# A change to a kernel

A Trainium2 kernel in Tile. Each change is traced through the code before it is run; then its result is given, and at the end why.

## The kernel

This version passes the check below. Parts that the changes do not touch are left out, as marked.

~~~python
from contextlib import ExitStack
import concourse.bass as bass
import concourse.tile as tile
from concourse import mybir
from concourse._compat import with_exitstack
from concourse.masks import make_identity
F32 = mybir.dt.float32
AF = mybir.ActivationFunctionType
ALU = mybir.AluOpType
AX = mybir.AxisListType
PSUM = bass.MemoryType.PSUM
P = 128
# ... lines 13 to 18 stand in the diff
    ctx: ExitStack,
    tc: tile.TileContext,
    x: bass.AP,
    W_in: bass.AP,
    conv_w: bass.AP,
    conv_b: bass.AP,
    dt_bias: bass.AP,
    A_log: bass.AP,
    D: bass.AP,
    gate_w: bass.AP,
    W_out: bass.AP,
    block_w: bass.AP,
    final_w: bass.AP,
    ffn_w: bass.AP,
    router_w: bass.AP,
    sw1: bass.AP,
    sb1: bass.AP,
    sw2: bass.AP,
    sb2: bass.AP,
    ew1: bass.AP,
    eb1: bass.AP,
    ew2: bass.AP,
    eb2: bass.AP,
    c: bass.AP,
    wmod: bass.AP,
    out: bass.AP,
):
    nc = tc.nc
    B, L, DM = x.shape
    NL, _, NPROJ = W_in.shape
    DI = W_out.shape[1]
    NH = D.shape[1]
    E, _, FH = ew1.shape
    NC = L // Q
    NB = DI // P
    NX = NB + 2
    KT = conv_w.shape[2]
    HB = P // HD
# ... lines 57 to 62 stand in the diff
    norm = ctx.enter_context(tc.tile_pool(name="norm", bufs=2))
    cT = const.tile([P, B], F32, name="cT")
    wm = const.tile([P, 6 * DM], F32, name="wm")
    bw = const.tile([P, NL], F32, name="bw")
    gw = const.tile([P, NL, NB], F32, name="gw")
    cw = const.tile([P, NL, NX, KT], F32, name="cw")
    cbias = const.tile([P, NL, NX], F32, name="cbias")
    dtb = const.tile([P, NL, NH], F32, name="dtb")
    negA = const.tile([P, NL, NH], F32, name="negA")
    Dch = const.tile([P, NL, NB], F32, name="Dch")
    fw = const.tile([P, DM], F32, name="fw")
    nw = const.tile([P, 1], F32, name="nw")
    hs = {}
    with nc.allow_non_contiguous_dma(reason="small parameters, laid out once"):
        nc.scalar.dma_start(cT, c.rearrange("b d -> d b"))
        nc.scalar.dma_start(wm, wmod)
        nc.gpsimd.dma_start(bw, block_w.rearrange("l p -> p l"))
        nc.gpsimd.dma_start(cw, conv_w.rearrange("l (k p) t -> p l k t", p=P))
        nc.gpsimd.dma_start(cbias, conv_b.rearrange("l (k p) -> p l k", p=P))
    ident = const.tile([P, P], F32, name="ident")
    make_identity(nc, ident)
    ones = const.tile([P, P], F32, name="ones")
    nc.gpsimd.memset(ones, 1.0)
    upto = const.tile([P, P], F32, name="upto")
# ... lines 87 to 92 stand in the diff
    nc.scalar.activation(sc, cT, AF.Silu)
    scb = const.tile([P, B, P], F32, name="scb")
    nc.vector.tensor_copy(scb, sc.unsqueeze(2).to_broadcast([P, B, P]))
    with nc.allow_non_contiguous_dma(reason="small parameters, laid out once"):
        nc.gpsimd.dma_start(
            dtb.rearrange("p l h -> p (l h)"),
# ... lines 99 to 110 left out
        nc.gpsimd.dma_start(fw, final_w.partition_broadcast(P))
        nc.gpsimd.dma_start(nw, ffn_w.unsqueeze(1))
    def step(gen):
        return gen is not None and next(gen, gen) is not gen
    def finish(gen):
        while step(gen):
            pass
# ... lines 118 to 123 stand in the diff
        rs = small.tile([P, NC], F32, tag="rs", name=f"rs{name}")
        for s in range(NC):
            nc.vector.bn_stats(st[:, s, :], xt[:, s, :])
        for s in range(NC):
            nc.vector.bn_aggr(mv[:, s, :], st[:, s, :])
        yield
        rsqrt(rs, mv[:, :, 1], 1.0, 1e-5)
        yield
        for s in range(NC):
            nc.vector.tensor_scalar(
                ht[:, s, :], xt[:, s, :], mv[:, s, 0:1], rs[:, s : s + 1], ALU.subtract, ALU.mult
            )
        nc.vector.tensor_mul(ht, ht, scale.unsqueeze(1).to_broadcast([P, NC, DM]))
        nc.vector.tensor_add(ht, ht, shift.unsqueeze(1).to_broadcast([P, NC, DM]))
        yield
# ... lines 139 to 147 stand in the diff
        yield
        hn = norm.tile([P, NC, DM], F32, tag="hn", name=f"hn{name}")
        for s in range(NC):
            nc.scalar.activation(hn[:, s, :], ht[:, s, :], AF.Copy, scale=rs[:, s : s + 1])
        for _ in range(rest):
            yield
        pt = bank(f"pt{name}")
        for s in range(NC):
            nc.tensor.transpose(pt[:, s * P : (s + 1) * P], hn[:, s, :], ident)
        hT = pool.tile([P, L], F32, tag="hT", name=f"hT{name}")
# ... lines 158 to 181 stand in the diff
        Wi, Wo, dg = {}, {}, {}
        hT, sz, xbc, px, pz = {}, {}, {}, {}, {}
        vs, us, rr, ww, dts, aa, pcs, cums, edec, dtd, crow, ecum = ({} for _ in range(12))
        dV, Ms, xTs, xds, xes, pg, py, st, gs, sqs, po = ({} for _ in range(11))
        def load_weights(l):
            Wi[l] = wp.tile([P, NPROJ], F32, tag="Wi", name=f"Wi{l}")
            nc.sync.dma_start(Wi[l], W_in[l])
            Wo[l] = wp.tile([P, NB, DM], F32, tag="Wo", name=f"Wo{l}")
            nc.sync.dma_start(Wo[l], W_out[l].rearrange("(k p) m -> p k m", p=P))
        def scale_weights(l):
            dg[l] = wp.tile([P, NB, P], F32, tag="dg", name=f"dg{l}")
            for k in range(NB):
# ... lines 194 to 205 stand in the diff
            hs[b] = ht
            yield from layernorm_mod(xt, md[:, 1, :], md[:, 0, :], ht, f"A{b}")
            yield from rms_transposed(b, 1e-5, bw[:, 0:1], f"A{b}", pbank, htp)
            hT[b] = hTs.pop(b)
        def renorm(u):
            l, b = divmod(u, B)
            yield from rms_transposed(b, 1e-5, bw[:, l + 1 : l + 2], f"_{u}", pbank, htp, NC - 2)
            hT[u + B] = hTs.pop(b)
        def project_x(v, k):
            l = v // B
            px[v, k] = pbank(f"px{v}_{k}")
            c0 = DI + k * P
            nc.tensor.matmul(px[v, k][:, :L], Wi[l][:, c0 : c0 + P], hT[v], start=True, stop=True)
        def project_z(v):
            l = v // B
            for k in range(NB):
                pz[v, k] = pbank(f"pz{v}_{k}")
                nc.tensor.matmul(pz[v, k][:, :L], Wi[l][:, k * P : (k + 1) * P], hT[v], start=True, stop=True)
        def conv_first(v, k):
# ... lines 225 to 227 left out
            nc.scalar.activation(
# ... lines 229 to 231 left out
                bias=cbias[:, l, k : k + 1],
                scale=cw[:, l, k, KT - 1 : KT],
# ... lines 234 to 244 left out
        def silu(v):
            sz[v] = szp.tile([P, NB, L], F32, tag="sz", name=f"sz{v}")
            for k in range(NB):
                nc.scalar.activation(sz[v][:, k, :], pz.pop((v, k))[:, :L], AF.Silu)
            nc.scalar.activation(xbc[v], xbc[v], AF.Silu)
        def project_dt(v):
            l = v // B
            g, bi = divmod(v, GROUP)
            pp = pbank(f"pdt{v}")
            for s in range(NC):
                nc.tensor.matmul(
                    pp[:, s * NH : (s + 1) * NH], hT[v][:, s * P : (s + 1) * P], Wi[l][:, DT0:], start=True, stop=True
                )
            if bi == 0:
                vs[g] = grp.tile([P, GROUP, n], F32, tag="v", name=f"v{g}")
            nc.vector.tensor_add(
                vs[g][:, bi, :].rearrange("p (s h) -> p s h", h=NH),
                pp[:, :n].rearrange("p (s h) -> p s h", h=NH),
# ... lines 263 to 269 stand in the diff
            m = GROUP * n
# ... lines 271 to 278 stand in the diff
            nc.vector.tensor_mul(r, q[:, 1, :], rec)
            nc.vector.tensor_mul(q[:, 2, :], q[:, 1, :], rec)
            nc.vector.scalar_tensor_tensor(w, q[:, 2, :], 0.25, r, ALU.mult, ALU.mult)
        def softplus_c(g):
            m = GROUP * n
            w = ww[g]
            u = pbank(f"spc{g}")[:, :m]
            nc.vector.tensor_scalar(u, w, 1.0 / 15, 1.0 / 13, ALU.mult, ALU.add)
            nc.vector.tensor_mul(u, u, w)
            for k in range(5, 2, -1):
                to = us[g] if k == 3 else u
                nc.vector.scalar_tensor_tensor(to, u, 1.0 / (2 * k + 1), w, ALU.add, ALU.mult)
        def softplus_d(g):
            l = g * GROUP // B
            m = GROUP * n
            r, w, v = rr.pop(g), ww.pop(g), vs.pop(g).rearrange("p g n -> p (g n)")
            u = pbank(f"spd{g}")[:, :m]
# ... lines 296 to 315 left out
        def sums_b(g):
            m = GROUP * n
            pc = pcs.pop(g)
            cums[g] = grp.tile([P, m], F32, tag="cum", name=f"cum{g}")
# ... lines 320 to 335 left out
        def decay_rows(i):
            u, s, g, h0 = where(i)
            dV[i] = df.tile([P, NH, Q], F32, tag="dV", name=f"dV{i}")
# ... lines 339 to 353 left out
        def decay_mask(i):
            nc.gpsimd.affine_select(
                out=dV[i],
                in_=dV[i],
                pattern=[[0, NH], [1, Q]],
                compare_op=ALU.is_ge,
                fill=-200.0,
                base=0,
                channel_multiplier=-1,
# ... lines 363 to 368 left out
        def transposes(i):
# ... lines 370 to 372 left out
            pt = psX.tile([P, 512], F32, tag="x", name=f"ptx{i}")
            for k in range(w // P):
                nc.tensor.transpose(pt[:, k * P : (k + 1) * P], xbc[u][:, k, t], ident)
            xTs[i] = w3.tile([P, DI + P], F32, tag="xT", name=f"xT{i}")
            nc.scalar.copy(xTs[i][:, :w], pt[:, :w])
        def weigh(i):
            u, s, g, h0 = where(i)
            xv = xTs[i][:, :DI].rearrange("p (h d) -> p h d", d=HD)
            xds[i] = w3.tile([P, NH, HD], F32, tag="xd", name=f"xd{i}")
            nc.gpsimd.tensor_mul(xds[i], xv, dts[g][:, h0 : h0 + NH].unsqueeze(2).to_broadcast([P, NH, HD]))
            if s < NC - 1:
                xes[i] = wk.tile([P, NH, HD], F32, tag="xe", name=f"xe{i}")
                nc.gpsimd.tensor_mul(
                    xes[i], xv, dtd[g][:, h0 : h0 + NH].unsqueeze(2).to_broadcast([P, NH, HD])
                )
        def gram(i):
            u, s, g, h0 = where(i)
            t = item_slice(i)
# ... lines 391 to 398 stand in the diff
            py[i] = psY.tile([P, 2 * NB, Q], F32, tag="y", name=f"py{i}")
            if s:
                for k in range(NB):
                    nc.tensor.matmul(
                        py[i][:, k, :],
                        st[i - 1][:, k * P : (k + 1) * P],
                        xbc[u][:, NB + 1, t],
# ... lines 406 to 409 left out
            if s < NC - 1:
                nc.tensor.matmul(
                    py[i][:, NB:, :],
                    xTs[i][:, DI:],
                    xes.pop(i).rearrange("p h d -> p (h d)"),
                    start=(s == 0),
                    stop=True,
                    skip_group_check=True,
                )
            xTs.pop(i)
        def state_decay(i):
# ... lines 421 to 427 stand in the diff
                    st[i - 1].rearrange("p (h d) -> p h d", d=HD),
                    edec[g][:, 1, h0 : h0 + NH].unsqueeze(2).to_broadcast([P, NH, HD]),
                )
        def state_next(i):
            u, s, g, h0 = where(i)
            if s:
                nc.vector.tensor_mul(py[i][:, :NB, :], py[i][:, :NB, :], ecum[u][:, :, s - 1, :])
            if s == NC - 1:
                return
            new = py[i][:, NB:, :].rearrange("p k q -> p (k q)")
            if s == 0:
                nc.scalar.copy(st[i], new)
            else:
                nc.vector.tensor_add(st[i], st[i], new)
        def chunk_out(i):
            u, s, g, h0 = where(i)
            l = u // B
            t = item_slice(i)
            xd, M = xds.pop(i), Ms.pop(i)
            for k in range(NB):
# ... lines 448 to 455 left out
                for j in range(HB):
                    h = k * HB + j
                    nc.tensor.matmul(
                        py[i][j * HD : (j + 1) * HD, k, :],
                        xd[:, h, :],
                        M[:, h, :],
                        start=False,
                        stop=True,
                        skip_group_check=True,
# ... lines 465 to 471 stand in the diff
            nc.scalar.activation(sqs[i], gs[i], AF.Square)
        def project_out(i):
            l = i // NC // B
            g, sq = gs.pop(i), sqs.pop(i)
            pp = psO.tile([P, 512], F32, tag="o", name=f"po{i}")
            for k in range(NB):
                nc.tensor.matmul(pp[:, DM : DM + 1], sq[:, k, :], ones[:, 0:1], start=(k == 0), stop=(k == NB - 1))
            for k in range(NB):
                nc.tensor.matmul(pp[:, :DM], g[:, k, :], Wo[l][:, k, :], start=(k == 0), stop=(k == NB - 1))
            po[i] = pp
        def out_scale(i):
            rs = small.tile([P, 1], F32, tag="rg", name=f"rg{i}")
            nc.vector.tensor_scalar(rs, po[i][:, DM : DM + 1], 1.0 / DI, 1e-5, ALU.mult, ALU.add)
            nc.gpsimd.tensor_tensor(rs, rs, mhalf[:, 0:1], ALU.pow)
            po[i] = po[i], rs
        def out_add(i):
            pp, rs = po.pop(i)
            b, s = i // NC % B, i % NC
            nc.vector.scalar_tensor_tensor(hs[b][:, s, :], pp[:, :DM], rs, hs[b][:, s, :], ALU.mult, ALU.add)
        def item(i):
            return 0 <= i < NI
        def unit(v):
            return 0 <= v < U
        def group_stages(p, stages):
            for stage, late in stages:
                q, r = divmod(p - late, NC)
                if r == 0 and unit(q) and q % GROUP == GROUP - 1:
                    stage(q // GROUP)
        actx.enter_context(tc.manual_schedule())
# ... lines 501 to 506 stand in the diff
            if (p + 2 * NC) % (NC * B) == 0 and unit(p // NC + 2):
                load_weights((p // NC + 2) // B)
            if p % (NC * B) == NC and unit(v):
                scale_weights(v // B)
            if p == NC:
                nc.scalar.activation(negA, negA, AF.Exp)
                nc.scalar.mul(negA, negA, -1.0)
            if (p + EARLY) % NC == 0 and 0 <= (p + EARLY) // NC < B:
                gens[(p + EARLY) // NC] = enter((p + EARLY) // NC)
            if t % NC == 3 and unit(t // NC - 1) and t // NC - 1 + B < U:
                gens[t // NC - 1 + B] = renorm(t // NC - 1)
# ... lines 518 to 553 left out
            if unit(vc):
                conv_tap(vc, jc, 2)
                conv_tap(vc, jc, 3)
                px.pop((vc, jc))
            for key in list(gens):
                if not step(gens[key]):
                    del gens[key]
            if j == 1 and unit(v):
                project_dt(v)
            group_stages(p, ((softplus_a, 2), (softplus_b, 3), (softplus_c, 5), (softplus_d, 6), (sums_b, 7)))
            if unit(v):
                project_x(v, j)
                conv_first(v, j)
            if j == 0 and unit(v - 1):
# ... lines 568 to 726 stand in the diff
    "L0_attn_conv_w",
    "L0_attn_conv_b",
    "L0_attn_dt_bias",
    "L0_attn_A_log",
    "L0_attn_D",
# ... lines 732 to 748 left out
def kernel(**inputs):
# ... lines 750 to 756 left out
    for name in _INS:
        a = _np.ascontiguousarray(inputs[name])
        arrays[f"in_{name}_dram"] = a
        args.append(
            nc.dram_tensor(f"in_{name}_dram", a.shape, _mybir.dt.from_np(a.dtype), kind="ExternalInput").ap()
        )
    shape = inputs["L0_attn_x"].shape
    args.append(nc.dram_tensor("out_0_dram", shape, _mybir.dt.float32, kind="ExternalOutput").ap())
# ... lines 765 to 768 left out
~~~

## The check

Each version is built for the chip and then run in the instruction-level simulator with its race detector on. The run must end, and the outputs must be finite and agree with the reference within bounds. A version can fail by a data race, a semaphore race, a deadlock, NaN or inf, wrong values, a read of memory that it has not written, or a refusal by the build. The simulator fills memory that was never written with NaN and refuses most reads of bytes that still belong to an earlier tile. Tile gives a tile its slot at its first write; tiles of one tag take their slots in the order in which the code first writes them, while other ready work may be reordered; a deadlock over slots is found when the kernel is built.

## Change 1, to the kernel above

~~~diff
--- before.py
+++ after.py
@@ -13,6 +13,7 @@
 Q = 128
 HD = 32
 GROUP = 2
+TT = 256
 LEAD = 4
 @with_exitstack
 def adaln_mamba_moe(
@@ -57,6 +58,10 @@
     FK = FH // P
     DT0 = NPROJ - NH
     E1 = E + 1
+    T = B * L
+    ER = T
+    NT = (2 * T + E * (TT - 1)) // TT
+    RW = DM + 2
     const = ctx.enter_context(tc.tile_pool(name="const", bufs=1))
     stay = ctx.enter_context(tc.tile_pool(name="stay", bufs=B))
     small = ctx.enter_context(tc.tile_pool(name="small", bufs=4))
@@ -87,6 +92,7 @@
     nc.gpsimd.affine_select(
         out=upto, in_=ones, pattern=[[1, P]], compare_op=ALU.is_ge, fill=0.0, base=0, channel_multiplier=-1
     )
+    unread = const.tile([P, DM], F32, name="unread")
     mhalf = const.tile([P, NC], F32, name="mhalf")
     nc.gpsimd.memset(mhalf, -0.5)
     sc = const.tile([P, B], F32, name="sc")
@@ -118,6 +124,9 @@
     def rsqrt(dst, src, scale, eps):
         nc.gpsimd.tensor_scalar(dst, src, scale, eps, ALU.mult, ALU.add)
         nc.gpsimd.tensor_tensor(dst, dst, mhalf[:, : dst.shape[1]], ALU.pow)
+    def squares(ht, ss):
+        for s in range(NC):
+            nc.scalar.activation(unread, ht[:, s, :], AF.Square, accum_out=ss[:, s : s + 1])
     def layernorm_mod(xt, scale, shift, ht, name):
         st = small.tile([P, NC, 6], F32, tag="st", name=f"st{name}")
         mv = small.tile([P, NC, 2], F32, tag="mv", name=f"mv{name}")
@@ -139,9 +148,7 @@
     def rms_transposed(b, eps, wcol, name, bank, pool, rest=1):
         ht = hs[b]
         ss = small.tile([P, NC], F32, tag="ss", name=f"ss{name}")
-        sq = norm.tile([P, NC, DM], F32, tag="hn", name=f"sqh{name}")
-        for s in range(NC):
-            nc.scalar.activation(sq[:, s, :], ht[:, s, :], AF.Square, accum_out=ss[:, s : s + 1])
+        squares(ht, ss)
         yield
         rs = small.tile([P, NC], F32, tag="rs", name=f"rr{name}")
         rsqrt(rs, ss, 1.0 / DM, eps)
@@ -158,24 +165,194 @@
         nc.scalar.activation(hT, pt[:, :L], AF.Copy, scale=wcol)
         hTs[b] = hT
     hTs = {}
+    fp = ctx.enter_context(tc.tile_pool(name="fp", bufs=1))
+    fx = ctx.enter_context(tc.tile_pool(name="fx", bufs=B))
+    frow = ctx.enter_context(tc.tile_pool(name="frow", bufs=3))
+    f1 = ctx.enter_context(tc.tile_pool(name="f1", bufs=1))
+    f2 = ctx.enter_context(tc.tile_pool(name="f2", bufs=2))
+    lists = ctx.enter_context(tc.tile_pool(name="lists", bufs=1, space=bass.MemoryType.DRAM))
+    rwT = fp.tile([P, E], F32, name="rwT")
+    b1 = fp.tile([P, E1, FK], F32, name="b1")
+    between = fp.tile([1, 1], F32, name="between")
+    b2 = fp.tile([E1, DM], F32, name="b2")
+    w1s = fp.tile([P, FH], F32, name="w1s")
+    w2s = fp.tile([P, FK, DM], F32, name="w2s")
+    rank = fp.tile([P, E], F32, name="rank")
+    below = fp.tile([P, P], F32, name="below")
+    base = fp.tile([P, NC, E], F32, name="base")
+    tok = fp.tile([P, NC], F32, name="tok")
+    blank = fp.tile([P, 2, RW], F32, name="blank")
+    taken = [fp.tile([P, E], F32, name="cum0")]
+    xg = lists.tile([E * ER + TT, RW], F32, name="xg")
+    yg = lists.tile([2 * T + TT, DM], F32, name="yg")
+    def prepare_experts():
+        with nc.allow_non_contiguous_dma(reason="small parameters, laid out once"):
+            nc.sync.dma_start(rwT, router_w.rearrange("e d -> d e"))
+            nc.sync.dma_start(b1[:, :E, :], eb1.rearrange("e (k p) -> p e k", p=P))
+            nc.sync.dma_start(b1[:, E, :], sb1.rearrange("(k p) -> p k", p=P))
+        nc.sync.dma_start(b2[:E, :], eb2)
+        nc.sync.dma_start(b2[E:, :], sb2.unsqueeze(0))
+        nc.sync.dma_start(w1s, sw1)
+        nc.sync.dma_start(w2s, sw2.rearrange("(k p) o -> p k o", p=P))
+        for e in range(E):
+            nc.gpsimd.memset(rank[:, e : e + 1], float(E - e))
+            nc.gpsimd.memset(base[:, :, e], float(e * ER))
+        nc.gpsimd.memset(taken[0], 0.0)
+        nc.gpsimd.memset(blank, 0.0)
+        exact = dict(allow_small_or_imprecise_dtypes=True)
+        yield
+        nc.gpsimd.tensor_sub(below, upto, ident)
+        nc.gpsimd.iota(tok, pattern=[[1, NC]], base=0, channel_multiplier=NC, **exact)
+        nc.gpsimd.iota(blank[:, :, DM + 1], pattern=[[1, 2]], base=2 * T, channel_multiplier=2, **exact)
+        for e in range(E + 1):
+            yield
+            n = ER if e < E else TT
+            nc.sync.dma_start(
+                xg[e * ER : e * ER + n, :].rearrange("(n p s) w -> p n (s w)", p=P, s=2),
+                blank.rearrange("p s w -> p (s w)").unsqueeze(1).to_broadcast([P, n // TT, 2 * RW]),
+            )
+        yield
+    gbs, xs, shared_in, scatters, late = {}, {}, {}, [], {}
+    def rejoin(b):
+        pm = pbank(f"pmF{b}")
+        nc.tensor.matmul(pm[:, : 4 * DM], scb[:, b, :], wm[:, 2 * DM :], start=True, stop=True)
+        pv = pm[:, : 4 * DM].rearrange("p (k d) -> p k d", d=DM)
+        gates = pv[:, 0:4:3, :]
+        yield
+        h = hs[b]
+        md = norm.tile([P, 2, DM], F32, tag="md", name=f"mdF{b}")
+        mag = f1.tile([P, 2, DM], F32, tag="mag", name=f"mag{b}")
+        sgn = f1.tile([P, 2, DM], F32, tag="sgn", name=f"sgn{b}")
+        nc.scalar.activation(mag, gates, AF.Abs)
+        nc.scalar.copy(md[:, 0, :], pv[:, 1, :])
+        nc.scalar.activation(md[:, 1, :], pv[:, 2, :], AF.Copy, bias=1.0)
+        ss = small.tile([P, NC], F32, tag="ss", name=f"ssF{b}")
+        squares(h, ss)
+        yield
+        nc.vector.tensor_scalar(sgn, gates, 0.0, 2.0, ALU.is_ge, ALU.mult)
+        nc.vector.tensor_scalar_max(mag, mag, 0.25)
+        gb = fx.tile([P, DM], F32, tag="gb", name=f"gb{b}")
+        gbs[b] = gb
+        ga = f1.tile([P, DM], F32, tag="ga", name=f"ga{b}")
+        nc.vector.scalar_tensor_tensor(ga, sgn[:, 0, :], -1.0, mag[:, 0, :], ALU.add, ALU.mult)
+        nc.vector.scalar_tensor_tensor(gb, sgn[:, 1, :], -1.0, mag[:, 1, :], ALU.add, ALU.mult)
+        nc.vector.tensor_mul(ga, ga, fw)
+        rs = small.tile([P, NC], F32, tag="rs", name=f"rrF{b}")
+        rsqrt(rs, ss, 1.0 / DM, 1e-5)
+        yield
+        for s in range(NC):
+            nc.vector.scalar_tensor_tensor(h[:, s, :], h[:, s, :], rs[:, s : s + 1], ga, ALU.mult, ALU.mult)
+        nc.vector.tensor_add(xs[b], xs[b], h)
+        yield from layernorm_mod(xs[b], md[:, 1, :], md[:, 0, :], h, f"F{b}")
+        ss = small.tile([P, NC], F32, tag="ss", name=f"ssG{b}")
+        squares(h, ss)
+        yield
+        rs = small.tile([P, NC], F32, tag="rs", name=f"rrG{b}")
+        rsqrt(rs, ss, 1.0 / DM, 1e-8)
+        yield
+        while scatters and scatters[0][0] <= b - 3:
+            scatter(*scatters.pop(0)[1:])
+        rows = [frow.tile([P, NC, RW], F32, tag=f"row{c}", name=f"row{c}_{b}") for c in range(2)]
+        for s in range(NC):
+            nc.scalar.activation(rows[0][:, s, :DM], h[:, s, :], AF.Copy, scale=rs[:, s : s + 1])
+        yield
+        pt = pbank(f"ptF{b}")
+        for s in range(NC):
+            nc.tensor.transpose(pt[:, s * P : (s + 1) * P], rows[0][:, s, :DM], ident)
+        nc.vector.tensor_copy(rows[1][:, :, :DM], rows[0][:, :, :DM])
+        yield
+        hT = h.rearrange("p s d -> p (s d)")
+        nc.scalar.activation(hT, pt[:, :L], AF.Copy, scale=nw)
+        yield
+        pr = pbank(f"pr{b}")
+        for s in range(NC):
+            nc.tensor.matmul(pr[:, s * E : (s + 1) * E], hT[:, s * P : (s + 1) * P], rwT, start=True, stop=True)
+        yield
+        def t3(tag):
+            return f2.tile([P, NC, E], F32, tag=tag, name=f"{tag}{b}")
+        def t2(tag):
+            return f2.tile([P, NC], F32, tag=tag, name=f"{tag}{b}")
+        def wide(col):
+            return col.unsqueeze(2).to_broadcast([P, NC, E])
+        p = t3("prob")
+        nc.scalar.activation(p.rearrange("p s e -> p (s e)"), pr[:, : NC * E], AF.Exp, scale=-1.0)
+        yield
+        rk = rank.unsqueeze(1).to_broadcast([P, NC, E])
+        nc.vector.tensor_scalar_add(p, p, 1.0)
+        nc.vector.reciprocal(p, p)
+        def first_largest(src, n):
+            m, r, oh = t2(f"m{n}"), t2(f"r{n}"), t3(f"oh{n}")
+            nc.vector.tensor_reduce(m, src, AX.X, ALU.max)
+            nc.vector.tensor_tensor(oh, src, wide(m), ALU.is_equal)
+            nc.vector.tensor_mul(oh, oh, rk)
+            nc.vector.tensor_reduce(r, oh, AX.X, ALU.max)
+            nc.vector.tensor_tensor(oh, oh, wide(r), ALU.is_equal)
+            return m, oh
+        m1, oh1 = first_largest(p, 1)
+        rest = t3("rest")
+        nc.vector.scalar_tensor_tensor(rest, oh1, -2.0, p, ALU.mult, ALU.add)
+        m2, oh2 = first_largest(rest, 2)
+        mx, before = t3("mx"), t3("before")
+        nc.vector.tensor_add(mx, oh1, oh2)
+        nc.vector.tensor_copy(before[:, 0, :], taken[b])
+        for s in range(1, NC):
+            nc.vector.tensor_add(before[:, s, :], before[:, s - 1, :], mx[:, s - 1, :])
+        taken.append(fp.tile([P, E], F32, name=f"cum{b + 1}"))
+        nc.vector.tensor_add(taken[b + 1], before[:, NC - 1, :], mx[:, NC - 1, :])
+        yield
+        den = t2("den")
+        nc.vector.scalar_tensor_tensor(den, m1, 1e-6, m2, ALU.add, ALU.add)
+        nc.vector.reciprocal(den, den)
+        cm = fx.tile([P, NC, E1], F32, tag="cm", name=f"cm{b}")
+        nc.vector.memset(cm[:, :, E:], 1.0)
+        nc.vector.tensor_mul(p, mx, p)
+        nc.vector.tensor_mul(cm[:, :, :E], p, wide(den))
+        for c, m in enumerate((m1, m2)):
+            nc.vector.tensor_mul(rows[c][:, :, DM], m, den)
+            nc.vector.tensor_scalar_add(rows[c][:, :, DM + 1], tok, float(c * T + b * L))
+        pp = pbank(f"pos{b}")
+        n = NC * E
+        nc.tensor.matmul(pp[:, :n], below, mx.rearrange("p s e -> p (s e)"), start=True, stop=False)
+        nc.tensor.matmul(pp[:, :n], ones, before.rearrange("p s e -> p (s e)"), start=False, stop=True)
+        yield
+        pos = t3("pos")
+        nc.vector.tensor_add(pos, pp[:, :n].rearrange("p (s e) -> p s e", e=E), base)
+        for c, oh in enumerate((oh1, oh2)):
+            at = t2(f"at{c}")
+            nc.vector.tensor_mul(oh, oh, pos)
+            nc.vector.tensor_reduce(at, oh, AX.X, ALU.add)
+            ix = frow.tile([P, NC], mybir.dt.uint32, tag=f"ix{c}", name=f"ix{c}_{b}")
+            nc.vector.tensor_copy(ix, at)
+            for s in range(NC):
+                scatters.append((b, xg, rows[c][:, s, :], ix[:, s : s + 1], "rows"))
+        shared_in[b] = hT, cm
+        yield
+    def scatter(to, of, ix, group):
+        nc.gpsimd.memset(between, 0.0)
+        i = nc.gpsimd.indirect_dma_start(
+            out=to, out_offset=bass.IndirectOffsetOnAxis(ap=ix, axis=0), in_=of, in_offset=None
+        )
+        tc.declare_no_dep(i.ins, group=group, reason="the rows that they write are distinct")
+        tc.add_to_no_dep_group(group, i.ins)
+    front = ctx.enter_context(ExitStack())
+    psP = front.enter_context(tc.tile_pool(name="psP", bufs=3, space=PSUM))
+    def pbank(name):
+        return psP.tile([P, 512], F32, tag="p", name=name)
     with ExitStack() as actx:
         wp = actx.enter_context(tc.tile_pool(name="wp", bufs=2))
-        xin = actx.enter_context(tc.tile_pool(name="xin", bufs=4))
         htp = actx.enter_context(tc.tile_pool(name="htp", bufs=4))
-        szp = actx.enter_context(tc.tile_pool(name="szp", bufs=5))
-        xbp = actx.enter_context(tc.tile_pool(name="xbp", bufs=6))
+        szp = actx.enter_context(tc.tile_pool(name="szp", bufs=4))
+        xbp = actx.enter_context(tc.tile_pool(name="xbp", bufs=5))
         grp = actx.enter_context(tc.tile_pool(name="grp", bufs=3))
+        one = actx.enter_context(tc.tile_pool(name="one", bufs=1))
         wk = actx.enter_context(tc.tile_pool(name="wk", bufs=2))
         w3 = actx.enter_context(tc.tile_pool(name="w3", bufs=3))
         df = actx.enter_context(tc.tile_pool(name="df", bufs=6))
         rows = actx.enter_context(tc.tile_pool(name="rows", bufs=3, space=bass.MemoryType.DRAM))
-        psP = actx.enter_context(tc.tile_pool(name="psP", bufs=3, space=PSUM))
         psX = actx.enter_context(tc.tile_pool(name="psX", bufs=1, space=PSUM))
         psG = actx.enter_context(tc.tile_pool(name="psG", bufs=1, space=PSUM))
         psY = actx.enter_context(tc.tile_pool(name="psY", bufs=2, space=PSUM))
         psO = actx.enter_context(tc.tile_pool(name="psO", bufs=1, space=PSUM))
-        def pbank(name):
-            return psP.tile([P, 512], F32, tag="p", name=name)
         U = NL * B
         NI = U * NC
         n = NC * NH
@@ -194,12 +371,12 @@
                 nc.gpsimd.tensor_scalar_mul(Wo[l][:, k, :], Wo[l][:, k, :], gw[:, l, k : k + 1])
                 nc.gpsimd.tensor_scalar_mul(dg[l][:, k, :], ident, Dch[:, l, k : k + 1])
         def enter(b):
-            xt = xin.tile([P, NC, DM], F32, tag="x", name=f"x{b}")
+            xs[b] = xt = fx.tile([P, NC, DM], F32, tag="x", name=f"x{b}")
             nc.sync.dma_start(xt, x[b].rearrange("(s p) d -> p s d", p=P))
             yield
             pm = pbank(f"pmA{b}")
             nc.tensor.matmul(pm[:, : 2 * DM], scb[:, b, :], wm[:, : 2 * DM], start=True, stop=True)
-            md = xin.tile([P, 2, DM], F32, tag="md", name=f"mdA{b}")
+            md = norm.tile([P, 2, DM], F32, tag="md", name=f"mdA{b}")
             nc.scalar.copy(md[:, 0, :], pm[:, :DM])
             nc.scalar.activation(md[:, 1, :], pm[:, DM : 2 * DM], AF.Copy, bias=1.0)
             ht = stay.tile([P, NC, DM], F32, tag="h", name=f"h{b}")
@@ -263,7 +440,7 @@
                 dtb[:, l, :].unsqueeze(1).to_broadcast([P, NC, NH]),
             )
         def softplus_a(g):
-            us[g] = u = grp.tile([P, GROUP * n], F32, tag="u", name=f"u{g}")
+            us[g] = u = one.tile([P, GROUP * n], F32, tag="u", name=f"u{g}")
             nc.scalar.activation(u, vs[g].rearrange("p g n -> p (g n)"), AF.Abs)
             nc.scalar.activation(u, u, AF.Exp, scale=-1.0)
         def softplus_b(g):
@@ -271,8 +448,8 @@
             u = us[g]
             q = pbank(f"spb{g}").rearrange("p (k m) -> p k m", m=m)
             rec = wk.tile([P, m], F32, tag="rec", name=f"rec{g}")
-            rr[g] = r = grp.tile([P, m], F32, tag="r", name=f"r{g}")
-            ww[g] = w = grp.tile([P, m], F32, tag="w", name=f"w{g}")
+            rr[g] = r = one.tile([P, m], F32, tag="r", name=f"r{g}")
+            ww[g] = w = one.tile([P, m], F32, tag="w", name=f"w{g}")
             nc.vector.tensor_scalar_add(q[:, 0, :], u, 2.0)
             nc.vector.reciprocal(rec, q[:, 0, :])
             nc.vector.tensor_scalar_mul(q[:, 1, :], u, 2.0)
@@ -391,8 +568,8 @@
             pg[i] = psG.tile([P, Q], F32, tag="g", name=f"pg{i}")
             nc.tensor.matmul(pg[i], xbc[u][:, NB, t], xbc[u][:, NB + 1, t], start=True, stop=True)
         def mix(i):
-            Ms[i] = wk.tile([P, NH, Q], F32, tag="M", name=f"M{i}")
-            nc.vector.tensor_mul(Ms[i], dV.pop(i), pg.pop(i).unsqueeze(1).to_broadcast([P, NH, Q]))
+            Ms[i] = dV.pop(i)
+            nc.vector.tensor_mul(Ms[i], Ms[i], pg.pop(i).unsqueeze(1).to_broadcast([P, NH, Q]))
         def state_out(i):
             u, s, g, h0 = where(i)
             t = item_slice(i)
@@ -421,7 +598,7 @@
             u, s, g, h0 = where(i)
             if s == NC - 1:
                 return
-            st[i] = w3.tile([P, DI], F32, tag="st", name=f"st{i}")
+            st[i] = wk.tile([P, DI], F32, tag="st", name=f"st{i}")
             if s:
                 nc.gpsimd.tensor_mul(
                     st[i].rearrange("p (h d) -> p h d", d=HD),
@@ -465,7 +642,7 @@
                     )
         def gate(i):
             u, s, g, h0 = where(i)
-            gs[i] = w3.tile([P, NB, Q], F32, tag="g", name=f"g{i}")
+            gs[i] = wk.tile([P, NB, Q], F32, tag="g", name=f"g{i}")
             nc.vector.tensor_mul(gs[i], py.pop(i)[:, :NB, :], sz[u][:, :, item_slice(i)])
         def square(i):
             sqs[i] = wk.tile([P, NB, Q], F32, tag="sq", name=f"sq{i}")
@@ -501,6 +678,13 @@
         gens = {}
         EARLY = 8
         for t in range(-NC * LEAD - EARLY, NI + 4):
+            if t == NC:
+                gens["experts"] = prepare_experts()
+            b, s = divmod(t - NC * (U - B) - NC - 2, NC)
+            if s == 0 and 0 <= b < B:
+                gens[U + b] = rejoin(b)
+            if scatters:
+                scatter(*scatters.pop(0)[1:])
             p = t + NC * LEAD
             v, j = divmod(p, NC)
             vc, jc = divmod(p - 1, NC)
@@ -568,159 +752,181 @@
                 project_z(v - 1)
             if item(t + 4):
                 decay_rows(t + 4)
-    fp = ctx.enter_context(tc.tile_pool(name="fp", bufs=1))
-    f2 = ctx.enter_context(tc.tile_pool(name="f2", bufs=2))
-    fx = ctx.enter_context(tc.tile_pool(name="fx", bufs=3))
-    psA = ctx.enter_context(tc.tile_pool(name="psA", bufs=4, space=PSUM))
-    psD = ctx.enter_context(tc.tile_pool(name="psD", bufs=2, space=PSUM))
+    fc = ctx.enter_context(tc.tile_pool(name="fc", bufs=1))
+    fh = ctx.enter_context(tc.tile_pool(name="fh", bufs=2))
+    fw3 = ctx.enter_context(tc.tile_pool(name="fw3", bufs=4))
+    psS = front.enter_context(tc.tile_pool(name="psS", bufs=2, space=PSUM))
+    def shared(b):
+        hT, cm = shared_in.pop(b)
+        pc = pbank(f"pcm{b}")
+        for s in range(NC):
+            nc.tensor.matmul(pc[:E1, s * P : (s + 1) * P], cm[:, s, :], ident, start=True, stop=True)
+        cmT = fh.tile([E1, L], F32, tag="cmT", name=f"cmT{b}")
+        nc.scalar.copy(cmT, pc[:E1, :L])
+        hd = fh.tile([P, FK, L], F32, tag="hds", name=f"hds{b}")
+        for k in range(FK):
+            ph = pbank(f"phs{b}_{k}")
+            nc.tensor.matmul(ph[:, :L], w1s[:, k * P : (k + 1) * P], hT, start=True, stop=True)
+            if k % 2:
+                nc.vector.tensor_scalar(hd[:, k, :], ph[:, :L], b1[:, E, k : k + 1], 0.0, ALU.add, ALU.max)
+            else:
+                nc.scalar.activation(hd[:, k, :], ph[:, :L], AF.Relu, bias=b1[:, E, k : k + 1])
+            yield
+        pe = psS.tile([P, NC, DM], F32, tag="d", name=f"pes{b}")
+        for s in range(NC):
+            t = slice(s * P, (s + 1) * P)
+            nc.tensor.matmul(pe[:, s, :], cmT[:, t], b2, start=True, stop=False)
+            for k in range(FK):
+                nc.tensor.matmul(pe[:, s, :], hd[:, k, t], w2s[:, k, :], start=False, stop=(k == FK - 1))
+            yield
+        acc = fh.tile([P, NC, DM], F32, tag="acc", name=f"acc{b}")
+        nc.vector.tensor_mul(acc, pe, gbs[b].unsqueeze(1).to_broadcast([P, NC, DM]))
+        nc.gpsimd.tensor_add(xs[b], xs[b], acc)
+    exact = dict(allow_small_or_imprecise_dtypes=True)
+    ahead = fc.tile([P, E, ER // TT], F32, name="ahead")
+    nc.gpsimd.iota(ahead, pattern=[[0, E], [TT, ER // TT]], base=0, channel_multiplier=0, **exact)
+    tiles = fc.tile([P, NT, E], F32, name="tiles")
+    nc.gpsimd.iota(tiles, pattern=[[1, NT], [0, E]], base=0, channel_multiplier=0, **exact)
+    tab = {}
+    def tables():
+        pn = pbank("pn")
+        nc.tensor.matmul(pn[:, :E], ones, taken[B], start=True, stop=True)
+        yield
+        full = fc.tile([P, E, ER // TT], F32, name="full")
+        nc.vector.tensor_tensor(
+            full, pn[:, :E].unsqueeze(2).to_broadcast([P, E, ER // TT]), ahead, ALU.is_gt
+        )
+        c = fc.tile([P, E], F32, name="c")
+        nc.vector.tensor_reduce(c, full, AX.X, ALU.add)
+        ends = fc.tile([P, E], F32, name="ends")
+        nc.vector.tensor_copy(ends, c)
+        for e in range(1, E):
+            nc.vector.tensor_add(ends[:, e : e + 1], ends[:, e - 1 : e], c[:, e : e + 1])
+        starts = fc.tile([P, E], F32, name="starts")
+        nc.vector.tensor_sub(starts, ends, c)
+        def wide(v):
+            return v.unsqueeze(1).to_broadcast([P, NT, E])
+        mine, past = (fc.tile([P, NT, E], F32, name=n) for n in ("mine", "past"))
+        nc.vector.tensor_tensor(past, tiles, wide(ends), ALU.is_ge)
+        nc.vector.tensor_tensor(mine, tiles, wide(starts), ALU.is_ge)
+        nc.vector.tensor_sub(mine, mine, past)
+        at, ex, row = (fc.tile([P, NT], F32, name=n) for n in ("at", "ex", "row"))
+        nc.vector.tensor_reduce(ex, past, AX.X, ALU.add)
+        nc.vector.tensor_tensor(past, tiles, wide(starts), ALU.subtract)
+        nc.vector.tensor_mul(past, past, mine)
+        nc.vector.tensor_reduce(at, past, AX.X, ALU.add)
+        nc.vector.tensor_scalar_mul(row, ex, float(ER))
+        nc.vector.scalar_tensor_tensor(row, at, float(TT), row, ALU.mult, ALU.add)
+        nc.vector.tensor_scalar_min(ex, ex, float(E - 1))
+        tab["to"] = to = fc.tile([P, 2, NT], mybir.dt.int32, name="to")
+        nc.vector.tensor_copy(to[:1, 0, :], ex[:1])
+        nc.vector.tensor_copy(to[:1, 1, :], row[:1])
+        yield
+        tab["b1"] = bs = fc.tile([P, NT, FK], F32, name="bs")
+        for k in range(FK):
+            nc.vector.tensor_mul(past, mine, wide(b1[:, :E, k]))
+            nc.vector.tensor_reduce(bs[:, :, k], past, AX.X, ALU.add)
+            yield
     def bank(name):
         return psA.tile([P, 512], F32, tag="a", name=name)
-    rwT = fp.tile([P, E], F32, name="rwT")
-    w1 = fp.tile([P, E1, FH], F32, name="w1")
-    b1 = fp.tile([P, E1, FK], F32, name="b1")
-    w2 = fp.tile([P, E1, FK, DM], F32, name="w2")
-    b2 = fp.tile([E1, DM], F32, name="b2")
-    with nc.allow_non_contiguous_dma(reason="small parameters, laid out once"):
-        nc.sync.dma_start(rwT, router_w.rearrange("e d -> d e"))
-        nc.sync.dma_start(b1[:, :E, :], eb1.rearrange("e (k p) -> p e k", p=P))
-        nc.sync.dma_start(b1[:, E, :], sb1.rearrange("(k p) -> p k", p=P))
-    nc.sync.dma_start(b2[:E, :], eb2)
-    nc.sync.dma_start(b2[E:, :], sb2.unsqueeze(0))
-    nc.sync.dma_start(w1[:, E, :], sw1)
-    nc.sync.dma_start(w2[:, E, :, :], sw2.rearrange("(k p) o -> p k o", p=P))
-    for e in range(E):
-        nc.sync.dma_start(w1[:, e, :], ew1[e])
-        nc.sync.dma_start(w2[:, e, :, :], ew2[e].rearrange("(k p) o -> p k o", p=P))
-    rank = fp.tile([P, E], F32, name="rank")
-    for e in range(E):
-        nc.gpsimd.memset(rank[:, e : e + 1], float(E - e))
-    gbs, xs = {}, {}
-    def rejoin(b):
-        xs[b] = fx.tile([P, NC, DM], F32, tag="x", name=f"xF{b}")
-        nc.sync.dma_start(xs[b], x[b].rearrange("(s p) d -> p s d", p=P))
-        pm = bank(f"pmF{b}")
-        nc.tensor.matmul(pm[:, : 4 * DM], scb[:, b, :], wm[:, 2 * DM :], start=True, stop=True)
-        pv = pm[:, : 4 * DM].rearrange("p (k d) -> p k d", d=DM)
-        gates = pv[:, 0:4:3, :]
-        sgn = f2.tile([P, 2, DM], F32, tag="sgn", name=f"sgn{b}")
-        nc.vector.tensor_scalar(sgn, gates, 0.0, 2.0, ALU.is_ge, ALU.mult)
-        mag = f2.tile([P, 2, DM], F32, tag="mag", name=f"mag{b}")
-        nc.scalar.activation(mag, gates, AF.Abs)
-        nc.vector.tensor_scalar_max(mag, mag, 0.25)
-        gb = f2.tile([P, DM], F32, tag="gb", name=f"gb{b}")
-        gbs[b] = gb
-        ga = f2.tile([P, DM], F32, tag="ga", name=f"ga{b}")
-        nc.vector.scalar_tensor_tensor(ga, sgn[:, 0, :], -1.0, mag[:, 0, :], ALU.add, ALU.mult)
-        nc.vector.scalar_tensor_tensor(gb, sgn[:, 1, :], -1.0, mag[:, 1, :], ALU.add, ALU.mult)
-        nc.vector.tensor_mul(ga, ga, fw)
-        md = norm.tile([P, 2, DM], F32, tag="md", name=f"mdF{b}")
-        nc.scalar.copy(md[:, 0, :], pv[:, 1, :])
-        nc.vector.tensor_scalar_add(md[:, 1, :], pv[:, 2, :], 1.0)
-        sq = norm.tile([P, NC, DM], F32, tag="hn", name=f"sqF{b}")
-        nc.scalar.activation(sq, hs[b], AF.Square)
-        ss = small.tile([P, NC], F32, tag="ss", name=f"ssF{b}")
-        nc.vector.tensor_reduce(ss, sq, AX.X, ALU.add)
-        rs = small.tile([P, NC], F32, tag="rs", name=f"rrF{b}")
-        rsqrt(rs, ss, 1.0 / DM, 1e-5)
-        yield
-        for s in range(NC):
-            nc.vector.scalar_tensor_tensor(
-                hs[b][:, s, :], hs[b][:, s, :], rs[:, s : s + 1], ga, ALU.mult, ALU.mult
-            )
-        nc.vector.tensor_add(xs[b], xs[b], hs[b])
-        yield from layernorm_mod(xs[b], md[:, 1, :], md[:, 0, :], hs[b], f"F{b}")
-        yield from rms_transposed(b, 1e-8, nw, f"F{b}", bank, fx)
-        yield
-        yield from route(b)
-    def route(b):
-        pr = bank(f"pr{b}")
-        for s in range(NC):
-            nc.tensor.matmul(
-                pr[:, s * E : (s + 1) * E], hTs[b][:, s * P : (s + 1) * P], rwT, start=True, stop=True
-            )
-        def t3(tag):
-            return f2.tile([P, NC, E], F32, tag=tag, name=f"{tag}{b}")
-        def t2(tag):
-            return f2.tile([P, NC], F32, tag=tag, name=f"{tag}{b}")
-        def wide(col):
-            return col.unsqueeze(2).to_broadcast([P, NC, E])
-        rk = rank.unsqueeze(1).to_broadcast([P, NC, E])
-        p = t3("prob")
-        nc.scalar.activation(p.rearrange("p s e -> p (s e)"), pr[:, : NC * E], AF.Exp, scale=-1.0)
-        yield
-        nc.vector.tensor_scalar_add(p, p, 1.0)
-        nc.vector.reciprocal(p, p)
-        def first_largest(src, n):
-            m, r, oh = t2(f"m{n}"), t2(f"r{n}"), t3(f"oh{n}")
-            nc.vector.tensor_reduce(m, src, AX.X, ALU.max)
-            nc.vector.tensor_tensor(oh, src, wide(m), ALU.is_equal)
-            nc.vector.tensor_mul(oh, oh, rk)
-            nc.vector.tensor_reduce(r, oh, AX.X, ALU.max)
-            nc.vector.tensor_tensor(oh, oh, wide(r), ALU.is_equal)
-            return m, oh
-        m1, oh1 = first_largest(p, 1)
-        rest = t3("rest")
-        nc.vector.scalar_tensor_tensor(rest, oh1, -2.0, p, ALU.mult, ALU.add)
-        m2, oh2 = first_largest(rest, 2)
-        den = t2("den")
-        nc.vector.scalar_tensor_tensor(den, m1, 1e-6, m2, ALU.add, ALU.add)
-        nc.vector.reciprocal(den, den)
-        cm = f2.tile([P, NC, E1], F32, tag="cm", name=f"cm{b}")
-        nc.gpsimd.memset(cm[:, :, E:], 1.0)
-        nc.vector.tensor_add(oh1, oh1, oh2)
-        nc.vector.tensor_mul(oh1, oh1, p)
-        nc.vector.tensor_mul(cm[:, :, :E], oh1, wide(den))
-        yield
-        pc = bank(f"pcm{b}")
-        for s in range(NC):
-            nc.tensor.matmul(pc[:E1, s * P : (s + 1) * P], cm[:, s, :], ident, start=True, stop=True)
-        cmT = f2.tile([E1, L], F32, tag="cmT", name=f"cmT{b}")
-        nc.scalar.copy(cmT, pc[:E1, :L])
-        routes[b] = cm, cmT
-    routes = {}
-    finish(rejoin(0))
-    for b in range(B):
-        cm, cmT = routes.pop(b)
-        acc = f2.tile([P, NC, DM], F32, tag="acc", name=f"acc{b}")
-        def hidden(e):
-            hd = f2.tile([P, FK, L], F32, tag="hd", name=f"hd{b}_{e}")
+    xts, w1x, w2x, rows_in, hds = {}, {}, {}, {}, {}
+    def fetch(j):
+        to = tab["to"]
+        e = nc.sync.value_load(to[:1, 0, j : j + 1], min_val=0, max_val=E - 1)
+        r = nc.sync.value_load(to[:1, 1, j : j + 1], min_val=0, max_val=E * ER)
+        w1x[j] = fw3.tile([P, FH], F32, tag="w1", name=f"w1_{j}")
+        nc.sync.dma_start(w1x[j], ew1[bass.ds(e, 1)].rearrange("o d h -> d (o h)"))
+        rows_in[j] = fw3.tile([P, 2, RW], F32, tag="rows", name=f"rows{j}")
+        nc.sync.dma_start(rows_in[j], xg[bass.ds(r, TT), :].rearrange("(p s) w -> p s w", s=2))
+        w2x[j] = fw3.tile([P, FK, DM], F32, tag="w2", name=f"w2_{j}")
+        nc.sync.dma_start(w2x[j], ew2[bass.ds(e, 1)].rearrange("o (k p) d -> p (o k) d", p=P))
+    def turn(j):
+        pt = psT.tile([P, 2, P], F32, tag="t", name=f"pt{j}")
+        for s in range(2):
+            nc.tensor.transpose(pt[:, s, :], rows_in[j][:, s, :DM], ident)
+        xts[j] = fh.tile([P, TT], F32, tag="xt", name=f"xt{j}")
+        nc.scalar.activation(xts[j], pt.rearrange("p s t -> p (s t)"), AF.Copy, scale=nw)
+    def hidden(j):
+        hds[j] = hd = fh.tile([P, FK, TT], F32, tag="hd", name=f"hd{j}")
+        xt, w1 = xts.pop(j), w1x.pop(j)
+        for half in range(2):
+            ph = bank(f"ph{j}_{half}").rearrange("p (k t) -> p k t", t=TT)
+            ks = range(half * FK // 2, (half + 1) * FK // 2)
+            for i, k in enumerate(ks):
+                nc.tensor.matmul(ph[:, i, :], w1[:, k * P : (k + 1) * P], xt, start=True, stop=True)
+            for i, k in enumerate(ks):
+                bias = tab["b1"][:, j, k : k + 1]
+                if half:
+                    nc.vector.tensor_scalar(hd[:, k, :], ph[:, i, :], bias, 0.0, ALU.add, ALU.max)
+                else:
+                    nc.scalar.activation(hd[:, k, :], ph[:, i, :], AF.Relu, bias=bias)
+    def combine(j):
+        hd, w2, rows = hds.pop(j), w2x.pop(j), rows_in.pop(j)
+        pe = psD.tile([P, 2, DM], F32, tag="d", name=f"pe{j}")
+        for s in range(2):
             for k in range(FK):
-                ph = bank(f"ph{b}_{e}_{k}")
-                nc.tensor.matmul(ph[:, :L], w1[:, e, k * P : (k + 1) * P], hTs[b], start=True, stop=True)
-                if k % 2:
-                    nc.vector.tensor_scalar(hd[:, k, :], ph[:, :L], b1[:, e, k : k + 1], 0.0, ALU.add, ALU.max)
-                else:
-                    nc.scalar.activation(hd[:, k, :], ph[:, :L], AF.Relu, bias=b1[:, e, k : k + 1])
-            return hd
-        def combine(e, hd):
-            pe = psD.tile([P, NC, DM], F32, tag="d", name=f"pe{b}_{e}")
-            for s in range(NC):
-                t = slice(s * P, (s + 1) * P)
-                if e == E:
-                    nc.tensor.matmul(pe[:, s, :], cmT[:, t], b2, start=True, stop=False)
-                for k in range(FK):
-                    nc.tensor.matmul(
-                        pe[:, s, :], hd[:, k, t], w2[:, e, k, :], start=(k == 0 and e < E), stop=(k == FK - 1)
-                    )
-            if e == E:
-                nc.scalar.copy(acc, pe)
-            else:
-                for s in range(NC):
-                    nc.vector.scalar_tensor_tensor(
-                        acc[:, s, :], pe[:, s, :], cm[:, s, e : e + 1], acc[:, s, :], ALU.mult, ALU.add
-                    )
-        coming = rejoin(b + 1) if b + 1 < B else None
-        order = [E, *range(E)]
-        hd = hidden(order[0])
-        for i, e in enumerate(order):
-            nxt = hidden(order[i + 1]) if i + 1 < len(order) else None
-            combine(e, hd)
-            hd = nxt
-            step(coming)
-        finish(coming)
-        nc.vector.tensor_mul(acc, acc, gbs[b].unsqueeze(1).to_broadcast([P, NC, DM]))
-        nc.vector.tensor_add(acc, acc, xs[b])
-        nc.sync.dma_start(out[b].rearrange("(s p) d -> p s d", p=P), acc)
+                nc.tensor.matmul(
+                    pe[:, s, :], hd[:, k, s * P : (s + 1) * P], w2[:, k, :], start=(k == 0), stop=(k == FK - 1)
+                )
+        ix = fh.tile([P, 2], mybir.dt.uint32, tag="ix", name=f"ix_{j}")
+        nc.vector.tensor_copy(ix, rows[:, :, DM + 1])
+        y = fh.tile([P, 2, DM], F32, tag="y", name=f"y{j}")
+        for s in range(2):
+            nc.vector.tensor_scalar_mul(y[:, s, :], pe[:, s, :], rows[:, s, DM : DM + 1])
+        for s in range(2):
+            scatter(yg, y[:, s, :], ix[:, s : s + 1], "results")
+    with tc.manual_schedule():
+        first = None
+        tail = [iter(rejoin_left) for rejoin_left in gens.values()]
+        making = None
+        b = 0
+        while True:
+            for g in list(tail):
+                if not step(g):
+                    tail.remove(g)
+            for _ in range(2):
+                if scatters:
+                    scatter(*scatters.pop(0)[1:])
+            if making is None and b < B and b in shared_in:
+                making = shared(b)
+                b += 1
+            if making is not None and not step(making):
+                making = None
+            if not tail and not tab:
+                tab["steps"] = tables()
+            if "steps" in tab and not step(tab["steps"]):
+                tab["steps"] = None
+            if not tail and making is None and b == B and not scatters and tab.get("steps", 0) is None:
+                break
+        front.close()
+        psT = ctx.enter_context(tc.tile_pool(name="psT", bufs=2, space=PSUM))
+        psA = ctx.enter_context(tc.tile_pool(name="psA", bufs=4, space=PSUM))
+        psD = ctx.enter_context(tc.tile_pool(name="psD", bufs=2, space=PSUM))
+        for j in range(3):
+            fetch(j)
+        turn(0)
+        turn(1)
+        hidden(0)
+        for j in range(NT):
+            if j + 3 < NT:
+                fetch(j + 3)
+            if j + 1 < NT:
+                hidden(j + 1)
+            if j + 2 < NT:
+                turn(j + 2)
+            combine(j)
+        for b in range(B):
+            ys = []
+            for c in range(2):
+                y = fw3.tile([P, NC, DM], F32, tag=f"y{c}", name=f"y{c}_{b}")
+                r = c * T + b * L
+                eng = nc.sync if c else nc.scalar
+                eng.dma_start(y, yg[r : r + L, :].rearrange("(p s) d -> p s d", s=NC))
+                ys.append(y)
+            nc.vector.tensor_add(ys[0], ys[0], ys[1])
+            nc.vector.tensor_mul(ys[0], ys[0], gbs[b].unsqueeze(1).to_broadcast([P, NC, DM]))
+            nc.vector.tensor_add(xs[b], xs[b], ys[0])
+            nc.sync.dma_start(out[b].rearrange("(s p) d -> p s d", p=P), xs[b])
 _INS = [
     "L0_attn_x",
     "L0_attn_W_in",
~~~

### Trace

1. Hunks in order.
- `TT = 256`, `T`, `ER = T`, `NT`, `RW = DM + 2`.
- `unread` and `squares`: a ScalarE Square with `accum_out`, replacing the `sq` tile of tag `hn`.
- Pools `fp`, `fx` (B), `frow` (3), `f1`, `f2` and DRAM `xg`, `yg` open before `actx`. `prepare_experts`, `rejoin` and `scatter` are added.
- `psP` moves to `front`. `xin` goes, `szp` 5→4, `xbp` 6→5, `one` (1) is new.
- `enter`: `x` in `fx`, `md` in `norm`.
- `u`, `r`, `w` move to `one`. `M` is formed in place in `dV`. `st`, `g` move to `wk` (2).
- The main loop starts `prepare_experts` and `rejoin(b)` and issues one scatter per trip.
- Tail: `shared`, `tables`, `fetch`/`turn`/`hidden`/`combine`, read-back of `yg`, pools `psS`, `psT`, `psA`, `psD`.

2. Shapes. `pm[:, : 4 * DM]` in a 512 bank and `wm` on P partitions give DM = 128. `project_x(v, j)` with j < NC, and `py` in one bank, give NB = 2, NC = 4, L = 512. `ph` viewed as (k t) with t = 256 holds two k per half, so FK = 4 at most. B and E are not printed.

3. PSUM banks. First phase: psP 3 + psX 1 + psG 1 + psY 2 + psO 1 = 8. Then psP 3 + psS 2. After `front.close()`: psT 2 + psA 4 + psD 2 = 8. In `combine` and `shared` the group of s = 0 stops before `start=True` of s = 1, so the cleared bits belong to a finished sum.

4. Does `rejoin` read `hs[b]` too early? For u = U−B+b it starts at t0 = 4(u+1)+2 and only writes `pm`. `squares(h, ss)` comes at t0+1 = 4(u+1)+3, the same offset at which `renorm` first reads the tile for a unit u of an earlier layer. For b = B−1, t0 = NI+2, inside the loop, and `tail` finishes the rest. The `out_add` call is in the lines left out.

5. `psP` with three slots. `pm` lives from t0 to t0+2, `pt` from t0+9 to t0+10, `pr` from t0+11 to t0+12, `pp` from t0+14 to t0+15.
- At t ≡ 0 the oldest generator writes `pp` while `pt` and `pm` are live and `px` is already read: 3.
- At the end of t ≡ 0, `px` and two `pz` join `pp`. For b = 0, p = 4(U−B)+36 and v = U−B+9, so four are live only if B ≥ 10. That value of B is not shown.

6. SBUF slots.
- `md(b)` lives from t0+1 to t0+5, and `md(b+2)` is written at t0+9.
- `mag`, `sgn`, `ga` end by t0+3, before the next b.
- `rows(b)` is written at t0+8. The scatters of b−3 were queued at t0+3 and `while scatters and scatters[0][0] <= b - 3` issues them first, which also frees `ix`.
- `u` runs from lateness 2 to 6 and the next group comes 8 trips later.
- `dV[i+6]` is written at the end of trip i+2. The readers of `dV`, `sz` and `xbc` are called in the lines left out.
- Tail: `fetch(j+3)` precedes `combine(j)`, so four `rows`/`w2` tiles are live in 4 slots. `hd` j and j+1 fit 2, and `xt` fits 2.
- The SBUF total cannot be formed without B, E and the hidden tiles.

7. Positions in `xg`. `upto[p, j]` is 1 for j ≥ p, so `below` is 1 for j > p, and the first matmul counts tokens of lower partitions in chunk s. `ones` × `before` adds earlier chunks and batches through `taken[b]`, with `taken[0]` set by memset. `base` adds e·T and an expert holds at most T tokens. The `"rows"` scatters therefore hit distinct rows below E·ER. All E·ER+TT rows of `xg` are filled from `blank` first, so `fetch` reads written bytes.

8. Tables. Example with `c` = 2, 0, 3: `ends` = 2, 2, 5 and `starts` = 0, 2, 2.
- j = 1: ex 0, at 1.
- j = 2: ex 2, at 0.
- j = 5: `past` is all 1, ex = E, `row` = E·ER, the all-blank block, then ex is clipped to E−1.
Only partition 0 of `to` is written and read. The bounds match `value_load`.

9. Values. `tok[p, s] = 4p + s`, the destination is `c*T + b*L + 4p + s`, and the read-back `"(p s) d -> p s d"` restores [p, s]. `nw` is applied after each transpose. The experts' output biases `eb2` enter by `cmT` × `b2`, and each result is scaled by `m * den`. The output is `xs + gb·shared + gb·(y0 + y1)`, the old formula. All 2T rows that are read back get one writer.

10. Are the `"results"` rows distinct, as `declare_no_dep` claims? The iota `base=2 * T, channel_multiplier=2` gives a blank row at (p, s) the index 2T+2p+s, the same in every tile. `combine` copies it with `tensor_copy(ix, rows[:, :, DM + 1])` and scatters all 128 partitions. Inside one DMA the indices are unique. Across tiles, every blank at (p, s) writes the same `yg` row.

11. Do two such tiles run together? NT is the worst-case count. As an illustration, B = 8 and E = 8 give T = 4096 and NT = (8192+2040)//256 = 39, while the used count is 32 plus about E/2. The last expert's partly filled tile is followed by all-blank tiles, each writing rows 2T to 2T+255. Unless the used count reaches NT, at least one adjacent pair overlaps.

12. What orders scatter (j, s) before (j+1, s)? `declare_no_dep` and `add_to_no_dep_group` remove the write-after-write edge on `yg`. `y` and `ix` sit in `fh` with 2 slots, so only j+2 waits for the completion of j. `memset(between, 0.0)` touches no operand of either DMA and waits on no DMA semaphore. The Trainium skill, DMA: Bandwidth & Descriptors, states that DMAs on one engine and queue are not ordered and that only the completion semaphore orders them. So two in-flight DMAs write the same DRAM rows with nothing between them. The rows are never read, so output values are unaffected.

13. Operands. GpSimd instructions (`tensor_sub`, iota, `tensor_add(xs, xs, acc)`) use SBUF only. Each VectorE instruction has at most one PSUM tensor input. The fill DMA repeats its source, not its destination.

14. Weighing. Indices, values, banks and the printed slot counts close. Slot depth in `szp`/`xbp`, `psP` for B ≥ 10 and the SBUF total rest on unseen numbers and remain possible build failures only. The fault that follows from printed lines is the unordered pair of scatters into the spare rows of `yg`, met in the last tiles of the expert loop. The forecast is a data race in DRAM. A pass would need the detector to overlook those rows.

Verdict before the run: it fails with a data race (chance of passing: 38 in 100).

### Result

The version failed with a data race.

~~~text
RaceCondition: Single-core race (core 0)
WRITE(yg_138) without proper synchronization with prior op WRITE(yg_138) that updates DMASW0_49 to 304, but this WRITE only waited on DMASW0_49 >= 288. Both are SDMA packets (numbered per (queue, engine) ring, over the whole run, in the order their producers registered them): prior is packet #144 on SWDGE queue 0 (qPoolDynamic) engine 12; current is packet #146 on SWDGE queue 0 (qPoolDynamic) engine 12: same ring (engine 12), but no packet from #144 up to (not including) #146 carries DMB or WB, and a bit on the later packet itself orders nothing before it. Remedy: DMB or WB on the earlier pack [cut]
Prior Instruction I-13574 :  PL DMACopy wait:S[DVE_49]>=2232 out=[dt.float32@yg_138_set:[[128, 8448], [1, 128]]] in=[dt.float32@y34_13568_set:[[256, 128], [1, 128]], dt.uint32@ix_34_13566_set:[[2, 128], [1, 1]], R[Pool_last_index_13572]] queue=qPoolDynamic mode=Copy oob_is_err=True cce_op=AluOpType.bypass single_packet=False ant_dge_precooked=False  update:S[DMASW0_49]+=16
Current Instruction I-13636 :  PL DMACopy wait:S[DVE_49]>=2237 out=[dt.float32@yg_138_set:[[128, 8448], [1, 128]]] in=[dt.float32@y35_13630_set:[[256, 128], [1, 128]], dt.uint32@ix_35_13628_set:[[2, 128], [1, 1]], R[Pool_last_index_13634]] queue=qPoolDynamic mode=Copy oob_is_err=True cce_op=AluOpType.bypass single_packet=False ant_dge_precooked=False  update:S[DMASW2_49]+=16
~~~

## Trying a fix

Steps 10 to 12 found it: the prior write sends `y34`, the current `y35`, both into `yg`. The latter waits for DMASW0_49 >= 288, but the former raises it to 304. The `"results"` promise needs blank destinations distinct per tile, so both the index and `yg` must grow with `j`.

~~~diff
--- before.py
+++ after.py
@@ -185,5 +185,5 @@
     taken = [fp.tile([P, E], F32, name="cum0")]
     xg = lists.tile([E * ER + TT, RW], F32, name="xg")
-    yg = lists.tile([2 * T + TT, DM], F32, name="yg")
+    yg = lists.tile([2 * T + NT * TT, DM], F32, name="yg")
     def prepare_experts():
         with nc.allow_non_contiguous_dma(reason="small parameters, laid out once"):
@@ -870,5 +870,8 @@
                 )
         ix = fh.tile([P, 2], mybir.dt.uint32, tag="ix", name=f"ix_{j}")
-        nc.vector.tensor_copy(ix, rows[:, :, DM + 1])
+        dest = fh.tile([P, 2], F32, tag="dest", name=f"dest{j}")
+        nc.vector.tensor_scalar(dest, rows[:, :, DM + 1], float(2 * T), float(j * TT), ALU.is_ge, ALU.mult)
+        nc.vector.tensor_add(dest, dest, rows[:, :, DM + 1])
+        nc.vector.tensor_copy(ix, dest)
         y = fh.tile([P, 2, DM], F32, tag="y", name=f"y{j}")
         for s in range(2):
~~~

Token rows keep their index below 2T. A blank in tile j goes to 2T + j*TT + 2p + s, below the new end of `yg`, so no two result scatters share a row. The integers are small enough for fp32. The cost is a larger DRAM tile and one small tag with two slots in `fh`. A fault in the read-back of `yg`, hidden so far by the early stop, remains the main risk. Chance of passing: 84 in 100.

The patched version passed the check.

In the simulator no race or second fault showed once tiles had separate spare rows; it was not run on a chip. The patch cures the fault: it adds no wait between scatters and keeps their overlap. It costs a larger `yg`, a small `dest` tag and two more VectorE instructions per tile. Dropping the `"results"` promise would be another place to mend, at the price of ordering the scatters.

## Why change 1 failed

The rule that decides is in the message and in the Trainium skill, DMA: Bandwidth & Descriptors, which agree: one engine and queue do not order two DMAs' writes.

Before the change nothing was scattered: each batch summed its experts in `acc`, whose accesses Tile tracked, and wrote its own rows of `out`.

By the code only the checker objects: these are plain copies, and the read-back stays below 2T (not run on a chip).

The trace in hindsight. Steps 10 and 12 decided it.

Step 11 overstates: "Unless the used count reaches NT, at least one adjacent pair overlaps". With NT−1 tiles used and the last exactly full, the single all-blank tile shares no row with its neighbour. Its B = 8 and E = 8 were given as an illustration. The 8448 rows of `yg` in the message are 2T+256, so T = 4096, and B = 8 with L = 512; E remains unprinted.

Steps 4 and 6 rested partly on left-out lines. The build succeeded and the patched version passed, which settles the `szp`, `xbp`, `psP` and SBUF doubts, and B = 8 is below step 5's limit of 10.

To carry over. When scatters are put in a `declare_no_dep` group on the claim that their rows are distinct, compute the destination index of padding rows as well as real ones, across neighbouring DMAs. Padding copied from one template lands on the same spare rows from every tile unless each tile adds its own offset.
